# A change to a kernel

A Trainium2 kernel in raw Bass. Each change is traced through the code before it is run; then its result is given, and at the end why.

## The inputs

From the reference program:

~~~python
kernel_name = 'mk_metaformer_d2_conv_nchw128_r4_ab1854'
~~~

The reference program's inputs, by name, type and shape:

~~~text
x: float32 [2, 32, 64, 64]
L0_conv_e0b0c1: float32 [32, 32, 3, 3]
L0_conv_e0b0c2: float32 [32, 32, 3, 3]
L0_conv_e0b1c1: float32 [32, 32, 3, 3]
L0_conv_e0b1c2: float32 [32, 32, 3, 3]
L0_conv_e1b0c1: float32 [32, 32, 3, 3]
L0_conv_e1b0c2: float32 [32, 32, 3, 3]
L0_conv_e1b0ds: float32 [32, 32, 1, 1]
L0_conv_e1b1c1: float32 [32, 32, 3, 3]
L0_conv_e1b1c2: float32 [32, 32, 3, 3]
L0_conv_e2b0c1: float32 [32, 32, 3, 3]
L0_conv_e2b0c2: float32 [32, 32, 3, 3]
L0_conv_e2b0ds: float32 [32, 32, 1, 1]
L0_conv_e2b1c1: float32 [32, 32, 3, 3]
L0_conv_e2b1c2: float32 [32, 32, 3, 3]
L0_conv_dec0w: float32 [32, 32, 2, 2]
L0_conv_dec1w: float32 [32, 32, 2, 2]
L0_ffn_gate_w: float32 [16, 32]
L0_ffn_gate_b: float32 [16]
L0_ffn_weight1: float32 [16, 33, 128]
L0_ffn_weight2: float32 [16, 129, 32]
L1_conv_Wv: float32 [32, 32]
L1_conv_bv: float32 [32]
L1_conv_Wom: float32 [32, 108]
L1_conv_bom: float32 [108]
L1_conv_Wo: float32 [32, 32]
L1_conv_gamma: float32 [32]
L1_conv_beta: float32 [32]
L1_conv_Wc: float32 [32, 32]
L1_ffn_gate_w: float32 [16, 32]
L1_ffn_gate_b: float32 [16]
L1_ffn_weight1: float32 [16, 33, 128]
L1_ffn_weight2: float32 [16, 129, 32]
~~~

## The kernel

This version passes the check below. Parts that the changes do not touch are left out, as marked.

~~~python
import itertools
from contextlib import ExitStack
import numpy as np
import concourse.bass as bass
from concourse import mybir
F32 = mybir.dt.float32
I32 = mybir.dt.int32
ALU = mybir.AluOpType
ACT = mybir.ActivationFunctionType
AX_X = mybir.AxisListType.X
NI, C, HW = 2, 32, 64
R = 4
# ... lines 13 to 15 left out
NQ = COLS // BANK
# ... lines 17 to 20 left out
G, K, CG = 4, 9, 8
SHIFT0 = -65
NSHIFT = 130
SPAN = 8
MAX_SPANS = (NSHIFT + SPAN - 1) // SPAN
MAX_PAIRS = NSHIFT // 2 + 1
MIN_TURNS = 2
NWORD = MAX_PAIRS * G * MAX_SPANS
TOP_SHIFT = NSHIFT - 1
SLOTS = K + 1
TAPS = K * HW
VROWS = HW + SPAN - 1
VN = VROWS * CG
PY = TOP_SHIFT + VROWS
PX = TOP_SHIFT + 6 + 1 + HW
PROW = PY * CG
PLANE = PX * PROW
NSTEPS = NSHIFT - 1
# ... lines 39 to 44 left out
DS = ["e1b0ds", "e2b0ds"]
# ... lines 46 to 49 left out
    at, out = 0, {}
# ... lines 51 to 61 left out
def constants():
# ... lines 63 to 83 left out
    put("half", np.tile(np.eye(2).reshape(1, 4), (128, 1)))
# ... lines 85 to 88 left out
    steps = SHIFT0 + np.arange(NSTEPS)
    low = np.where(steps > SHIFT0, steps, FAR)
    put("steps", np.tile(np.concatenate([low, steps]), (128, 1)))
# ... lines 92 to 96 left out
def tap_lists():
    t = np.zeros(1 << K, np.int64)
    for mask in range(1 << K):
        taps = [k for k in range(K) if mask >> k & 1]
        if len(taps) == K:
            taps = taps[1:]
        taps = taps[::-1]
# ... lines 104 to 110 left out
def metaformer_kernel(nc, x, convw, gate_w, gate_b, w1, w2, w2b, wcat, wo, gamma, beta,
                      wct, consts, tap_table, bias_rows, out):
    with ExitStack() as ctx:
        def sb(name, shape, dt=F32):
            return ctx.enter_context(nc.sbuf_tensor(name, shape, dt))
        def sem(name):
            return ctx.enter_context(nc.semaphore(name))
        planes = nc.dram_tensor("planes", [NI * G * PLANE], F32, kind="Internal").ap()
        X = sb("X", [128, COLS])
# ... lines 120 to 131 left out
        arena = sb("arena", [128, 47300])
        def area(at, n):
            return arena[:, at:at + n]
# ... lines 135 to 143 left out
        def skewed(at, size):
            nb, w = size // R + 1, size + 2
            n = NI * nb * w
            return tuple(area(a, n).rearrange("p (n y x) -> p n y x", n=NI, y=nb) for a in (at, at + n))
# ... lines 148 to 150 left out
        f1s = area(27080, 512).rearrange("p (n y x) -> p n y x", n=NI, y=8)
        mid = area(27592, 512).rearrange("p (n y x) -> p n y x", n=NI, y=8)
# ... lines 153 to 171 left out
        own_pool = area(32400, 64).rearrange("p (j c) -> p j c", j=2)
        own_rep = area(32656, 128).rearrange("p (a c) -> p a c", a=4)
        pool_bd = area(32784, 128).rearrange("p (a n e) -> p a n e", a=4, n=NI)
        hid_in = area(32912, 128)[0:32, :]
        own = area(33040, 72)
# ... lines 177 to 195 stand in the diff
        unit_words = area(45000, G * MAX_SPANS).bitcast(I32)
        reach = area(45068, 2 * G * MAX_SPANS * K).rearrange("p (h g i k) -> p h g i k", h=2, g=G, k=K)
        unit_taps = area(46292, G * MAX_SPANS)
        unit_rows = area(46360, 4 * G * MAX_SPANS).rearrange("p (h t) -> p h t", h=4)
        spread_in = area(43246, 144)[0:72, :].rearrange("p (h j) -> p h j", h=2)
# ... lines 201 to 212 left out
        own_shift = area(46640, SPAN + 4)
# ... lines 214 to 227 left out
        ln_std, ln_rstd, ln_out = sem("ln_std"), sem("ln_rstd"), sem("ln_out")
# ... lines 229 to 247 left out
        d_cols, d_words, words_read = sem("d_cols"), sem("d_words"), sem("words_read")
        pads_zero, z_bank = sem("pads_zero"), sem("z_bank")
        hat_abs, hat_y, hy_ready, ax_ready, first_hats, own_shifts = (
            sem("hat_abs"), sem("hat_y"), sem("hy_ready"), sem("ax_ready"), sem("first_hats"), sem("own_shifts"))
        v_loaded = [sem("v_loaded0"), sem("v_loaded1")]
# ... lines 253 to 258 stand in the diff
            sem("d_varm"))
        d_std, d_sc, d_bn, d_zs, d_wc = sem("d_std"), sem("d_sc"), sem("d_bn"), sem("d_zs"), sem("d_wc")
        stored = sem("stored")
        def bank(t, q):
            return t[:, q * BANK:(q + 1) * BANK]
        def rows_of(t, q):
            return bank(t, q).rearrange("p (b x) -> p b x", x=HW)
        def block_rows(t, q):
            return t[:, :].rearrange("p (b n x) -> p n b x", n=NI, x=HW)[:, q // 2, NY // 2 * (q % 2):NY // 2 * (q % 2) + NY // 2]
        def windows(t, n, y0, ny, step=1, dx=0, w=None):
            w = w or t[0].shape[3] - 2
            x = slice(dx, dx + (w - 1) * step + 1, step)
            return (t[0][:, n, y0:y0 + (ny - 1) * step + 1:step, x],
                    t[1][:, n, y0 + 1:y0 + (ny - 1) * step + 2:step, x])
        CONVS = [("e0b0c1", A[0], A[1], None, None, 64), ("e0b0c2", A[1], A[2], A[0], None, 64),
# ... lines 274 to 278 left out
        CHUNKS, FIRST_CHUNK = [], []
        for i, cv in enumerate(CONVS):
            FIRST_CHUNK.append(len(CHUNKS))
            halves = 2 if cv[5] == 64 else 1
            CHUNKS += [(i, n, cv[5] // R // halves * h, cv[5] // R // halves) for n in range(NI) for h in range(halves)]
        def image_done(i, n):
            return FIRST_CHUNK[i] + (2 * n + 2 if CONVS[i][5] == 64 else n + 1)
        def psum_view(j):
            i, n, y0, ny = CHUNKS[j]
# ... lines 288 to 298 left out
        OM_GROUPS = [(0, 3), (3, 3), (6, 3), (9, 3), (12, 3), (15, 1)]
# ... lines 300 to 310 left out
        def hold(eng, value, lo, hi, reg=None, at_least=None, at_most=None):
            reg = reg or eng.alloc_register(f"held{next(held)}")
            if at_most is None and at_least is None:
                eng.reg_mov(reg, value)
                return eng.snap(reg, min_val=lo, max_val=hi)
            raw_value = scratch_of(eng)
            eng.reg_mov(raw_value, value)
            if at_most is not None:
                eng.reg_alu(reg if at_least is None else raw_value, eng.snap(raw_value), at_most, op=ALU.min)
            if at_least is not None:
                eng.reg_alu(reg, eng.snap(raw_value), at_least, op=ALU.max)
            return eng.snap(reg, min_val=lo, max_val=hi)
# ... lines 323 to 328 left out
        def registers(eng, *names):
            regs = {}
            for name in names:
                regs[name] = eng.alloc_register(name)
                eng.reg_mov(regs[name], 0)
            return regs
        def group_start(eng, g):
            found = []
            for i in (0, 2):
                reg = eng.alloc_register(f"start{next(held)}")
# ... lines 339 to 349 stand in the diff
        def unit_word(eng, regs, at, name="word"):
            return load(eng, regs[name], words, at)
        def row_pairs(eng, word, reg):
            return hold(eng, word >> 16 & 15, 1, SPAN // 2, reg=reg)
        def tap_pairs(eng, word, reg):
            return hold(eng, word >> 12 & 15, 1, 5, reg=reg)
        def next_column(eng, regs, here, ic, nc):
            more = hold(eng, ic + 1 < nc, 0, 1, reg=regs["more"])
            rest = hold(eng, nc * -1 + MAX_SPANS, 0, MAX_SPANS - 1, reg=regs["rest"])
            return hold(eng, here + 1 + rest - more * rest, 0, G * MAX_SPANS, reg=regs["after"])
        UNIT = G * MAX_SPANS
        def following(eng, regs, g, ic, nc, own, after):
            more = hold(eng, ic + 1 < nc, 0, 1, reg=regs["more"]) if g < G - 1 else None
            if g == G - 1:
                return g, own[0], hold(eng, own[1] + ic * SPAN + SPAN, 0, TOP_SHIFT, reg=regs["next_y"], at_most=TOP_SHIFT), ic + 1
            return (hold(eng, more * -1 + (g + 1), g, g + 1, reg=regs["next_g"]),
                    hold(eng, more * (own[0] - after[0]) + after[0], 0, TOP_SHIFT, reg=regs["next_x"]),
                    hold(eng, more * (own[1] + ic * SPAN + SPAN - after[1]) + after[1], 0, TOP_SHIFT, reg=regs["next_y"],
                         at_most=TOP_SHIFT), None)
        def load_ffn(sp, f):
# ... lines 370 to 373 left out
            for n in range(NI):
# ... lines 375 to 377 left out
            sp.dma_start(gb, bass.AP(gate_b.tensor, f * EXP, [[0, 8], [1, EXP], [1, 1]])).then_inc(ffn_in, 16)
# ... lines 379 to 381 left out
        def dcn_sync(sp, l, regs):
# ... lines 383 to 386 left out
            else:
                for b in range(2):
                    sp.wait_ge(v_loaded[b], hold(sp, sp.snap(regs["units"]) * 16, 0, 1 << 20))
                    sp.sem_inc(sp_turn, 1)
            for n in range(NI):
                dst = bass.AP(planes.tensor, n * G * PLANE - SHIFT0 * PROW - SHIFT0 * CG,
                              [[PROW, HW], [PLANE, G], [1, HW * CG]])
                sp.dma_start(dst, VAL4[64 * n:64 * n + 64].rearrange("p g y c -> p g (y c)")).then_inc(d_vst, 16)
            sp.wait_ge(d_vst, 32 * (l + 1))
            sp.wait_ge(d_rng, l + 1)
            def load_rows(b, g, x, y):
                for j in range(2):
                    src = bass.AP(planes.tensor, g * PLANE + x * PROW + y * CG + j * PROW,
                                  [[PROW, HW], [G * PLANE, NI], [1, VN]])
                    sp.dma_start(Vt[64 * j:64 * j + 64, b], src).then_inc(v_loaded[b], 16)
            def weighed(g, ip, ic):
                count = row_pairs(sp, unit_word(sp, regs, ip * UNIT + (ic + g * MAX_SPANS)), regs["rows"])
                sp.reg_add(regs["steps"], regs["steps"], count * 4)
                sp.reg_add(regs["units"], regs["units"], 1)
                sp.wait_ge(m_ready, sp.snap(regs["steps"]))
# ... lines 407 to 409 left out
            sp.reg_add(regs["units"], regs["units"], 2)
            sp.wait_ge(d_cols, l + 1)
            sp.dma_start(words.rearrange("p (i w) -> p i w", w=UNIT), unit_words[0:MAX_PAIRS, :]).then_inc(d_words, 16)
            group += [group_start(sp, g) for g in range(1, G)]
            sp.wait_ge(d_words, 16 * (l + 1))
            for g in range(G):
                xlo, ylo = group[g]
# ... lines 417 to 422 stand in the diff
                            weighed(g, i * 2 + (b - 2), ic)
                            x = hold(sp, xlo + i * 4 + 2 * b, 0, TOP_SHIFT + 6, reg=regs["x"], at_most=TOP_SHIFT + 6)
                            load_rows(b, g, x, y)
                    ng, nx, ny, _ = following(sp, regs, g, ic, nc_, (xlo, ylo), after)
                    for b in range(2):
                        weighed(g, m * 2 + (b - 2), ic)
                        load_rows(b, ng, nx + 2 * b, ny)
            sp.sem_inc(words_read, 1)
        def load_image(eng, n):
            for r in range(R):
                src = bass.AP(x.tensor, n * C * HW * HW + r * HW, [[HW * HW, C], [R * HW, NY], [1, HW]])
                eng.dma_start(X[32 * r:32 * r + 32, n * 1024:(n + 1) * 1024].rearrange("p (y x) -> p y x", x=HW), src)\
                    .then_inc(x_in[n], 16)
        def store(eng, quadrants):
            for q in range(NQ):
                eng.wait_ge(x_upd, 3 * NQ + q + 1)
                n, half = divmod(q, 2)
                for r in quadrants:
                    dst = bass.AP(out.tensor, n * C * HW * HW + half * 8 * R * HW + r * HW,
                                  [[HW * HW, C], [R * HW, 8], [1, HW]])
                    eng.dma_start(dst, bank(X, q)[32 * r:32 * r + 32, :].rearrange("p (y x) -> p y x", x=HW))\
                        .then_inc(stored, 16)
        @block.sync
        def _(sp):
# ... lines 447 to 452 left out
                sp.dma_start(Wcat[rows], wcat).then_inc(small_in, 16)
                sp.dma_start(biases[32 * r:32 * r + 2], bias_rows.rearrange("h (t j) -> h t j", t=3)).then_inc(small_in, 16)
                sp.dma_start(wraw[rows, 0, :], wo).then_inc(small_in, 16)
                sp.dma_start(wraw[rows, 1, :], wct).then_inc(small_in, 16)
            sp.dma_start(tap_lut[:, :], tap_table).then_inc(small_in, 16)
# ... lines 458 to 498 stand in the diff
            pool.wait_ge(x_in[1], 16 * R)
            for r in range(R):
                pool.dma_start(raw[32 * r:32 * r + 32, :], convw).then_inc(raw_in, 16)
            pool.wait_ge(w_zero, 3)
            pool.wait_ge(raw_in, 16 * R)
            made = [0]
            def scaled_copy(dst, src, by):
                if made[0]:
                    pool.wait_ge(w_ready, made[0])
                pool.tensor_scalar(dst, src, by, None, ALU.mult).then_inc(w_ready, 1)
# ... lines 509 to 541 left out
        def banded_act(act):
            act.wait_ge(w_zero, 1)
            act.wait_ge(raw_in, 16 * R)
            for one in BANDS[0]:
                dst, src = band(0, *one)
                act.activation(dst, src, ACT.Copy, scale=BN_S).then_inc(t_ready, 1)
        def banded_dve(dve):
            dve.wait_ge(w_zero, 1)
            dve.wait_ge(raw_in, 16 * R)
            for one in BANDS[1]:
                dst, src = band(1, *one)
                dve.tensor_scalar(dst, src, BN_S, None, ALU.mult).then_inc(t_ready, 1)
# ... lines 554 to 579 left out
        def ln_dve(dve, i, src, ready, dst, after=None, beside=None):
# ... lines 581 to 593 left out
            for q in range(NQ):
                dve.wait_ge(ln_wide, NQ * i + q + 1)
                dve.tensor_tensor(dst(q), rows_of(XCt, q), rows_of(psA, q), ALU.mult).then_inc(ln_out, 1)
# ... lines 597 to 603 left out
        def unet_pe(pe):
# ... lines 605 to 611 left out
            for j, (i, n, y0, ny) in enumerate(CHUNKS):
                name, src, _, res, ds_src, size = CONVS[i]
# ... lines 614 to 653 left out
            for q in range(NQ):
                n, half = divmod(q, 2)
# ... lines 656 to 667 left out
        def unet_act(act):
            for q in range(NQ):
                n, half = divmod(q, 2)
                y0 = 8 * half
                u = bank(U, q).rearrange("p (y x) -> p y x", x=HW)
                act.wait_ge(ln_out, q + 1)
# ... lines 674 to 676 left out
            for j, (i, n, y0, ny) in enumerate(CHUNKS):
# ... lines 678 to 680 left out
                act.activation(top[TOP, n, y0:y0 + ny, 1:size + 1], ps[TOP], ACT.Relu).then_inc(evac_top, 1)
                act.activation(top[LAST, n, y0 + 1:y0 + ny + 1, 1:size + 1], ps[LAST], ACT.Relu).then_inc(evac_top, 1)
        def x0_below(dve):
            def after(q):
# ... lines 685 to 687 left out
                for qq in (q - 1, q):
                    y0 = 8 * (qq % 2)
                    u = bank(U, qq).rearrange("p (y x) -> p y x", x=HW)
                    dve.wait_ge(ln_out, qq + 1)
# ... lines 692 to 694 left out
        def unet_dve(dve):
            for j, (i, n, y0, ny) in enumerate(CHUNKS):
# ... lines 697 to 712 left out
                if 6 <= i <= 7:
                    q = 2 * (i - 6) + n
                    m, y = q // 2, q % 2 * 8
                    dst = bank(X, q).rearrange("p (y x) -> p y x", x=HW)
                    for rows, dy in ((TOP, 0), (LAST, 1)):
                        dve.scalar_tensor_tensor(out=dst[rows], in0=A[0][0][rows, m, y + dy:y + dy + 8, 1:65], scalar=BN_S,
                                                 in1=dst[rows], op0=ALU.mult, op1=ALU.add).then_inc(f0_added, 1)
# ... lines 720 to 726 left out
            for q in range(NQ):
                dve.wait_ge(up_sum, NI + q + 1)
# ... lines 729 to 751 left out
        def ffn_pe(pe, f):
# ... lines 753 to 758 left out
            for pr in range(NQ):
                pe.wait_ge(ln_out, NQ * (1 if f == 0 else 3) + pr + 1)
# ... lines 761 to 828 left out
        def ffn_act(act, f):
# ... lines 830 to 837 left out
            act.activation(Ee[:, 0:TOK], LG, ACT.Exp, bias=nmax, accum_out=esum).then_inc(f_exp, 1)
            act.wait_ge(f_chosen, 2 * f + 2)
            act.activation(cexp, chosen, ACT.Exp, bias=nmax).then_inc(f_cexp, 1)
# ... lines 841 to 849 left out
        def ffn_dve(dve, f):
# ... lines 851 to 853 left out
            dve.tensor_tensor(Gh.rearrange("p h (a e) -> p h a e", a=2),
                              graw.rearrange("p (h a e) -> p h a e", h=1, a=1).broadcast_to([128, 2, 2, EXP]),
                              const("half").rearrange("p (h a e) -> p h a e", h=2, e=1).broadcast_to(
                                  [128, 2, 2, EXP]), ALU.mult).then_inc(f_gw, 1)
            dve.memset(Ee[:, TOK:TOK + 8], 0.0).then_inc(f_one, 1)
            dve.wait_ge(f_lg, f + 1)
            dve.tensor_scalar(LG.rearrange(by_token, b=4, r=R),
                              psA.rearrange("p (r b x) -> p b r x", r=R, x=HW)[:, 0:4], gb, None, ALU.add).then_inc(f_lgs, 1)
# ... lines 862 to 864 left out
            dve.tensor_tensor(spread.rearrange("p (q j) -> p q j", q=4),
                              top8.rearrange("p (q j) -> p q j", q=1).broadcast_to([128, 4, 8]),
                              const("quarter").rearrange("p (q j) -> p q j", j=1).broadcast_to([128, 4, 8]),
                              ALU.mult).then_inc(f_ex, 1)
# ... lines 869 to 878 left out
            dve.tensor_scalar(nmax, back_ps[:, 32:33], -1.0, None, ALU.mult).then_inc(f_max, 1)
            dve.tensor_tensor(picked.rearrange("p (q j) -> p q j", q=4),
                              back_ps[:, 0:32].rearrange("p (q j) -> p q j", q=4),
                              const("quarter").rearrange("p (q j) -> p q j", j=1).broadcast_to([128, 4, 8]),
                              ALU.mult).then_inc(f_msk, 1)
# ... lines 884 to 886 left out
            dve.tensor_scalar(drop, keep, -1.0, -LOW, ALU.add, ALU.mult).then_inc(f_msk, 1)
            dve.tensor_tensor(chosen, keep, top8, ALU.mult).then_inc(f_chosen, 1)
# ... lines 889 to 903 left out
            dve.tensor_tensor(own_pool, T1[:, 0:64].rearrange("p (j c) -> p j c", j=2),
                              const("parity").rearrange("p (j c) -> p j c", c=1).broadcast_to([128, 2, C]),
                              ALU.mult).then_inc(f_own, 1)
# ... lines 907 to 910 left out
            dve.tensor_scalar(own_rep, own_sum.rearrange("p (a c) -> p a c", a=1).broadcast_to([128, 4, C]), rden, None,
                              ALU.mult).then_inc(f_rep, 1)
            dve.wait_ge(f_spread, f + 1)
            dve.tensor_tensor(pool_bd,
                              T0[:, 0:32].rearrange("p (a n e) -> p a n e", a=1, n=NI).broadcast_to([128, 4, NI, EXP]),
                              own[:, 8:72].rearrange("p (a n e) -> p a n e", a=4, n=1).broadcast_to(
                                  [128, 4, NI, EXP]), ALU.mult).then_inc(f_bd, 1)
# ... lines 918 to 931 left out
        def om_out(i, r):
            y0, ny = OM_GROUPS[i]
# ... lines 934 to 937 left out
        def dcn_pe(pe, l, regs):
# ... lines 939 to 941 left out
            for i, (y0, ny) in enumerate(OM_GROUPS):
                q = 3 if i == 0 else 4
                if l == 0:
                    pe.wait_ge(ln_out, 2 * NQ + q)
# ... lines 946 to 980 left out
            if l == 0:
                pe.sem_inc(w_sum, LEAD)
                pe.sem_inc(acc_sum, LEAD)
            pe.wait_ge(d_words, 16 * (l + 1))
            def sums(b, next_at):
                word = pe.snap(regs["word"], min_val=0, max_val=(1 << 23) - 1)
# ... lines 987 to 992 left out
                with pe.Fori(0, pairs):
                    for i, h in itertools.product(range(2), range(2)):
                        pe.wait_ge(p_ready, pe.snap(regs["taps"]) + (2 * i + h + 1))
                        pe.sem_inc(pe_turn, 1)
# ... lines 997 to 1005 left out
            def accumulate(g, b):
                with pe.Fori(0, pe.snap(regs[f"rows{b}"], min_val=1, max_val=SPAN // 2)):
                    for i, h in itertools.product(range(2), range(2)):
                        pe.wait_ge(m_ready, pe.snap(regs["steps"]) + (2 * i + h + 1))
# ... lines 1010 to 1013 left out
            for g in range(G):
                m, nc_ = group_counts(pe, g)
                with pe.Fori(0, nc_) as ic:
                    here = ic + g * MAX_SPANS
                    after = next_column(pe, regs, here, ic, nc_)
# ... lines 1019 to 1024 left out
                    sums(1, after)
# ... lines 1026 to 1044 left out
                    pe.matmul(bank(psA, q), Wc_bd[:, :], bank(Zt, q), start=True, stop=True).then_inc(d_wc, 1)
        def val_out(k):
            return (VAL.rearrange("p (n b x) -> p b n x", n=NI, b=NY)[:, 4 * k:4 * k + 4],
                    bank(psA, k).rearrange("p (b n x) -> p b n x", b=4, n=NI))
        def smp_out(g):
            return (SMP.rearrange("p (y g c) -> p g y c", g=G, c=CG)[:, g],
# ... lines 1051 to 1057 stand in the diff
                    for dst, src in om_out(i, r):
                        act.activation(dst, src, ACT.Copy).then_inc(d_act, 1)
            planes_of = OM.rearrange("p j y -> p (j y)")
            def shift_at(at):
                return lambda i: const("shift")[:, bass.ds(at + i, 1)]
            def own_at(at):
                return lambda i: own_shift[:, at + i:at + i + 1]
            def hats(dst, src, column, done):
                n = dst.shape[1]
                for i in range(n):
                    act.activation(dst[:, i], src, ACT.Abs, bias=column(i)).then_inc(hat_abs, 1)
                act.reg_add(regs["abses"], regs["abses"], n)
                act.wait_ge(hat_abs, act.snap(regs["abses"]))
                if done is not ax_ready:
                    act.sem_inc(act_turn, 1)
                act.activation(dst, dst, ACT.Relu, bias=1.0, scale=-1.0).then_inc(done, 1)
# ... lines 1074 to 1088 stand in the diff
            for b in range(2):
                pair_hats(b, 0, own_at(SPAN + 2 * b))
            act.wait_ge(d_rng, l + 1)
            group = [group_start(act, g) for g in range(G)]
            act.wait_ge(d_words, 16 * (l + 1))
# ... lines 1094 to 1114 stand in the diff
                act.activation(dst, src, ACT.Copy).then_inc(d_smp, 1)
            act.wait_ge(words_read, l + 1)
            for k in range(1, NQ, 2):
                act.wait_ge(d_turn, NQ * l + k + 1)
                dst, src = val_out(k)
                act.activation(dst, src, ACT.Copy).then_inc(d_val, 1)
            act.wait_ge(d_varm, l + 1)
            act.wait_ge(d_dev, 3 * l + 3)
            act.activation(small[:, 11:12], T1[:, 0:1], ACT.Sqrt, bias=const("eps5")).then_inc(d_std, 1)
            act.wait_ge(d_sc, 4 * l + 4)
            for q in range(NQ):
                if l == 0:
                    act.activation(block_rows(T2, q), rows_of(psA, q), ACT.Relu, bias=small[:, 14:15],
                                   scale=small[:, 13:14]).then_inc(d_bn, 1)
                else:
                    act.activation(bank(Zt, q), bank(psA, q), ACT.Identity, bias=small[:, 14:15],
                                   scale=small[:, 13:14]).then_inc(d_bn, 1)
        def dcn_dve(dve, l, regs):
            if l == 0:
                dve.wait_ge(small_in, 16 * (4 * R + 3))
                rs = const("rowsel")
                for w, i in ((Wo_bd, 0), (Wc_bd, 1)):
                    dve.tensor_tensor(w[:, :].rearrange("p (r c) -> p r c", r=R),
# ... lines 1138 to 1144 stand in the diff
                dve.memset(ax_pad, 0.0).then_inc(pads_zero, 1)
                dve.memset(zero_bank, 0.0).then_inc(z_bank, 1)
                dve.sem_inc(hy_ready, 1)
            else:
                dve.wait_ge(hy_ready, dve.snap(regs["due"]) + 1)
                dve.sem_inc(dve_turn, 1)
                dve.wait_ge(ax_ready, dve.snap(regs["hats"]))
                dve.sem_inc(dve_turn, 1)
                for b in range(2):
                    dve.wait_ge(v_loaded[b], dve.snap(regs["loads"]))
                    dve.sem_inc(dve_turn, 1)
            for i in range(NOM):
                dve.wait_ge(d_om, NOM * l + i + 1)
                for r in (2, 3):
                    for dst, src in om_out(i, r):
                        dve.tensor_copy(dst, src).then_inc(d_dve, 1)
# ... lines 1161 to 1175 left out
                step(dve.tensor_scalar(step_cmp[:, h], const("steps", 72)[:, NSTEPS * h:NSTEPS * (h + 1)],
                                       extreme[0:72, h:h + 1], None, ALU.is_le))
# ... lines 1178 to 1236 left out
            step(dve.tensor_scalar(last, last, float(SPAN), 0.0, ALU.min, ALU.max))
            step(dve.tensor_scalar(unit_taps, unit_taps, 2048.0, 4096.0, ALU.add, ALU.max))
            settle()
            step(dve.tensor_scalar(first, first, float(SPAN - 1), None, ALU.min))
# ... lines 1241 to 1248 left out
            step(dve.tensor_scalar(last, count, -2.0, float(SPAN), ALU.mult, ALU.add))
            step(dve.scalar_tensor_tensor(out=unit_taps, in0=count, scalar=65536.0, in1=unit_taps, op0=ALU.mult, op1=ALU.add))
# ... lines 1251 to 1253 left out
            dve.scalar_tensor_tensor(out=unit_words, in0=first, scalar=1048576.0, in1=unit_taps, op0=ALU.mult,
                                     op1=ALU.add).then_inc(d_cols, 1)
            def held_in(name, top, low=0):
                return dve.snap(regs[name], min_val=low, max_val=top)
            def fetch_list(b, word):
                dve.reg_alu(regs["taken"], regs[word], 511, op=ALU.bitwise_and)
                dve.reg_load(regs[f"list{b}"], tap_lut[0:1, bass.ds(held_in("taken", 511), 1)])
            def count_pairs(b):
                dve.reg_alu(regs["taken"], regs[f"word{b}"], 12, op=ALU.logical_shift_right)
                dve.reg_alu(regs[f"pairs{b}"], regs["taken"], 15, op=ALU.bitwise_and)
            def first_tap(b):
                dve.reg_alu(regs["first"], regs[f"list{b}"], 15, op=ALU.bitwise_and)
# ... lines 1266 to 1275 stand in the diff
            step(ins)
            dve.wait_ge(d_words, 16 * (l + 1))
            for b in range(2):
                unit_word(dve, regs, UNIT * b, f"word{b}")
                fetch_list(b, f"word{b}")
                count_pairs(b)
            dve.reg_mov(regs["here"], 0)
# ... lines 1283 to 1286 left out
            def weights(b, rows_at, beside=None, at=None):
                first_tap(b)
                dve.reg_add(regs["hats"], regs["hats"], 1)
                dve.wait_ge(ax_ready, dve.snap(regs["hats"]))
                dve.sem_inc(dve_turn, 1)
                with dve.Fori(0, held_in(f"pairs{b}", 5, 1)):
                    for i, h in itertools.product(range(2), range(2)):
                        if h == 0:
                            slot = held_in("second", 16 * K) * (HW // 16) if i else held_in("first", K - 1) * HW
                        along_y = hys[i][:, bass.ds(rows_at, HY)].rearrange("p (s t) -> p s t", s=SPAN)[:, :, bass.ds(slot, HW)]
                        along_x = axs[i][:, b, h:h + 1, bass.ds(slot, HW)]
                        dve.tensor_tensor(Pt[:, i, h].rearrange("p (s y) -> p s y", s=SPAN), along_y,
                                          along_x.broadcast_to([128, SPAN, HW]), ALU.mult)\
# ... lines 1300 to 1309 left out
                        dve.reg_add(regs["slots"], regs["slots"], 1)
            def weigh(b):
                dve.reg_alu(regs["taken"], regs[f"word{b}"], 16, op=ALU.logical_shift_right)
                dve.reg_alu(regs["bound"], regs["taken"], 15, op=ALU.bitwise_and)
                dve.reg_alu(regs["step"], regs[f"word{b}"], 20, op=ALU.logical_shift_right)
                dve.sem_inc(rows_begun, 1)
                dve.wait_ge(v_loaded[b], dve.snap(regs["loads"]) + (32 - 16 * b))
                dve.reg_add(regs["loads"], regs["loads"], 16)
                with dve.Fori(0, held_in("bound", SPAN // 2, 1)):
                    s = held_in("step", SPAN - 2)
                    for i, h in itertools.product(range(2), range(2)):
                        w = psA[:, bass.ds((s + i) * HW + (1024 * b + BANK * h), HW)]
                        v = Vt[:, b, h, bass.ds((s + i) * CG, HW * CG)]
                        dve.tensor_tensor(Mt[:, i, h].rearrange("p (y c) -> p y c", c=CG), v.rearrange("p (y c) -> p y c", c=CG),
                                          w.rearrange("p (y c) -> p y c", c=1).broadcast_to([128, HW, CG]), ALU.mult)\
                            .wait_op(acc_sum, regs["steps"], "sem-ge").then_inc(m_ready, 1)
                        if (i, h) == (0, 1):
                            fetch_list(b, "coming")
                        elif (i, h) == (1, 0):
                            dve.reg_mov(regs[f"word{b}"], regs["coming"])
                            count_pairs(b)
                        dve.reg_add(regs["steps"], regs["steps"], 1)
                    dve.reg_add(regs["step"], regs["step"], 2)
            def next_at():
                return dve.snap(regs["at"], min_val=0, max_val=NWORD - 1)
            for g in range(G):
# ... lines 1336 to 1342 stand in the diff
                    dve.wait_ge(hy_ready, dve.snap(regs["due"]) + 1)
                    dve.sem_inc(dve_turn, 1)
                    weights(0, rows_at, columns)
                    after = dve.snap(regs["after"], min_val=0, max_val=G * MAX_SPANS)
                    with dve.Fori(1, m):
                        weights(1, rows_at, at=next_at())
                        weigh(0)
                        dve.reg_add(regs["at"], regs["at"], UNIT)
                        weights(0, rows_at, at=next_at())
                        weigh(1)
                        dve.reg_add(regs["at"], regs["at"], UNIT)
                    weights(1, rows_at, at=after)
                    weigh(0)
# ... lines 1356 to 1363 stand in the diff
            for g in range(0, G, 2):
                dst, src = smp_out(g)
                dve.tensor_copy(dst, src).then_inc(d_smp, 1)
            dve.wait_ge(words_read, l + 1)
            for k in range(0, NQ, 2):
                dve.wait_ge(d_turn, NQ * l + k + 1)
                dst, src = val_out(k)
                dve.tensor_copy(dst, src).then_inc(d_val, 1)
# ... lines 1372 to 1379 left out
            dve.tensor_tensor(small[:, 12:13], small[:, 12:13], small[:, 12:13], ALU.mult).then_inc(d_dev, 1)
# ... lines 1381 to 1386 left out
            dve.tensor_tensor(small[:, 13:14], small[:, 13:14], vecs[:, 0:1], ALU.mult).then_inc(d_sc, 1)
            dve.wait_ge(d_sc, 4 * l + 2)
            dve.tensor_tensor(small[:, 15:16], T0[:, 0:1], small[:, 13:14], ALU.mult).then_inc(d_sc, 1)
# ... lines 1390 to 1401 left out
        def _(pe):
            pe.wait_ge(ln_cst_in, 16)
            regs = registers(pe, "taps", "steps", "word", "pairs", "rows0", "rows1", "more", "rest", "after")
# ... lines 1405 to 1410 left out
            for l in range(2):
                dcn_pe(pe, l, regs)
            ln_pe(pe, 3, X, x_updated(2))
            ffn_pe(pe, 1)
        @block.scalar
# ... lines 1416 to 1422 stand in the diff
            unet_act(act)
            act.wait_ge(cst_in, 16)
            ln_act(act, 1, "eps5")
            ffn_act(act, 0)
            ln_act(act, 2, "eps6")
# ... lines 1428 to 1433 left out
        def _(dve):
            dve.memset(biases[:, :, :], 0.0).then_inc(biases_zero, 1)
            dve.wait_ge(ln_cst_in, 16)
            regs = registers(dve, "slots", "steps", "hats", "due", "rows_at", "here", "at", "rest", "loads", "word0", "word1", "list0", "list1", "pairs0",
                             "pairs1", "first", "second", "taken", "coming", "step", "bound", "more", "after", "next_g")
# ... lines 1439 to 1444 left out
            ln_dve(dve, 0, X, x_loaded, lambda q: rows_of(U, q), after=x0_below(dve), beside=banded_dve)
# ... lines 1446 to 1450 left out
            dve.reg_mov(regs["slots"], 1)
            dve.reg_mov(regs["steps"], 1)
# ... lines 1453 to 1456 left out
def prepare(inputs):
# ... lines 1458 to 1461 left out
    ds = np.stack([a("L0_conv_" + n)[:, :, 0, 0] for n in DS]).transpose(2, 0, 1).reshape(C, 64)
# ... lines 1463 to 1465 left out
    def planes(t):
        n = t.shape[0]
        off = t[:, :, 0:18].reshape(n, G, 3, 3, 2).transpose(0, 4, 1, 3, 2)
        mask = t[:, :, 18:27].reshape(n, 1, G, 3, 3).transpose(0, 1, 2, 4, 3)
# ... lines 1470 to 1472 left out
    bias = np.concatenate([planes(bom)[0], a("L1_conv_bv")])
# ... lines 1474 to 1502 left out
~~~

## The check

Each version is built for the chip and then run in the instruction-level simulator with its race detector on. The run must end, and the outputs must be finite and agree with the reference within bounds. A version can fail by a data race, a semaphore race, a deadlock, NaN or inf, wrong values, a read of memory that it has not written, or a refusal by the build. The simulator fills memory that was never written with NaN and refuses most reads of bytes that still belong to an earlier tile.

## Change 1, to the kernel above

~~~diff
--- before.py
+++ after.py
@@ -177,19 +177,22 @@
         OM = area(0, 108 * HW).rearrange("p (j y) -> p j y", y=HW)
         VAL4 = area(6912, 2048).rearrange("p (g y c) -> p g y c", g=G, c=CG)
         SMP = area(6912, 2048)
-        HY = SPAN * SLOTS * HW
-        hy = area(8960, 2 * HY)
+        ROW = SLOTS * HW
+        HY = SPAN * ROW
+        THIRD = 31288 - 8960
+        hy = area(8960, THIRD + HY + HW)
+        third_hy = area(31288, HY + HW)
         PAD = 0
         ax = area(19200, 4 * SLOTS * HW).rearrange("p (b j t) -> p b j t", b=2, j=2)
-        hys = [area(8960 + at, 2 * HY) for at in (HW, 0)]
+        hys = [area(8960 + at, THIRD + HY) for at in (HW, 0)]
         axs = [area(19200 + at, 4 * SLOTS * HW).rearrange("p (b j t) -> p b j t", b=2, j=2) for at in (HW, 0)]
         SHT = U
         T2 = area(25344, COLS)
         VAL = area(27392, COLS)
         Zt = area(29440, COLS)
-        Pt = area(34680, 2048).rearrange("p (i h t) -> p i h t", i=2, h=2)
-        Mt = area(36728, 2048).rearrange("p (i h t) -> p i h t", i=2, h=2)
-        Vt = area(40824, 2 * NI * VN).rearrange("p (b n t) -> p b n t", b=2, n=NI)
+        Pt = area(36472, 2048).rearrange("p (i h t) -> p i h t", i=2, h=2)
+        Mt = area(38520, 2048).rearrange("p (i h t) -> p i h t", i=2, h=2)
+        Vt = area(40568, 2 * NI * VN).rearrange("p (b n t) -> p b n t", b=2, n=NI)
         seen = area(43100, 144)
         tally = area(43244, 2)
         words = area(26800, NWORD)[0:1, :].bitcast(I32)
@@ -253,6 +256,7 @@
         p_ready, w_sum, m_ready, acc_sum, pe_turn = (sem("p_ready"), sem("w_sum"),
                                                                sem("m_ready"), sem("acc_sum"), sem("pe_turn"))
         act_turn, dve_turn, sp_turn = sem("act_turn"), sem("dve_turn"), sem("sp_turn")
+        hat_b, mask_done, third_zero = sem("hat_b"), sem("mask_done"), sem("third_zero")
         rows_begun, pool_turn = sem("rows_begun"), sem("pool_turn")
         d_smp, d_turn, d_val, d_wo, d_st, d_agg, d_mean, d_dev, d_varm = (
             sem("d_smp"), sem("d_turn"), sem("d_val"), sem("d_wo"), sem("d_st"), sem("d_agg"), sem("d_mean"), sem("d_dev"),
@@ -339,11 +343,18 @@
                 eng.reg_load(reg, ranges[0:1, 4 * g + i:4 * g + i + 1])
                 found.append(eng.snap(reg, min_val=0, max_val=TOP_SHIFT))
             return found
-        def group_counts(eng, g):
+        def group_counts(eng, g, rows=False):
             reg = eng.alloc_register(f"counts{next(held)}")
             eng.reg_load(reg, counts[0:1, g:g + 1])
             both = eng.snap(reg, min_val=4 * MIN_TURNS + 1024 * SPAN, max_val=NSHIFT + 4 + 1024 * (NSHIFT + SPAN))
-            return hold(eng, (both & 1023) >> 2, MIN_TURNS, MAX_PAIRS // 2), hold(eng, both >> 13, 1, MAX_SPANS)
+            turns, chunks = hold(eng, (both & 1023) >> 2, MIN_TURNS, MAX_PAIRS // 2), hold(eng, both >> 13, 1, MAX_SPANS)
+            return (turns, chunks) if not rows else (turns, chunks, hold(eng, (both >> 10) - (2 * SPAN - 2), 0, NSHIFT + SPAN))
+        def rows_behind(eng, g, ic, yrows):
+            return hold(eng, yrows - ic * SPAN, 2, SPAN, reg=None, at_least=2, at_most=SPAN)
+        def first_rows(g):
+            return g % 2 * HY
+        def rows_of_chunk(eng, g, ic, regs, name):
+            return hold(eng, (ic & 1) * (THIRD - first_rows(g)) + first_rows(g), 0, THIRD, reg=regs[name])
         def load(eng, reg, table, at):
             eng.reg_load(reg, table[0:1, bass.ds(at, 1)])
             return eng.snap(reg, min_val=0, max_val=(1 << 31) - 1)
@@ -417,6 +428,7 @@
                 after = group[g + 1] if g < G - 1 else None
                 m, nc_ = group_counts(sp, g)
                 with sp.Fori(0, nc_) as ic:
+                    sp.reg_add(regs["spans"], regs["spans"], 1)
                     y = hold(sp, ylo + ic * SPAN, 0, TOP_SHIFT, at_most=TOP_SHIFT)
                     with sp.Fori(1, m) as i:
                         for b in range(2):
@@ -458,41 +470,60 @@
             sp.dma_start(vecs[:, 0:1], bass.AP(gamma.tensor, 0, [[0, R], [1, C], [1, 1]])).then_inc(small_in, 16)
             sp.dma_start(vecs[:, 1:2], bass.AP(beta.tensor, 0, [[0, R], [1, C], [1, 1]])).then_inc(small_in, 16)
             load_ffn(sp, 0)
-            regs = registers(sp, "steps", "units", "word", "rows", "more", "next_g", "next_x", "next_y", "x")
+            regs = registers(sp, "spans", "steps", "units", "word", "rows", "more", "next_g", "next_x", "next_y", "x")
             for l in range(2):
                 dcn_sync(sp, l, regs)
+            sp.wait_ge(hy_ready, hold(sp, sp.snap(regs["spans"]) + 1, 1, 1 << 12))
+            sp.sem_inc(sp_turn, 1)
             load_ffn(sp, 1)
             store(sp, (0, 1))
             sp.wait_ge(stored, 16 * R * NQ)
         def dcn_pool(pool, l, regs):
             planes_of = OM.rearrange("p j y -> p (j y)")
+            if l == 0:
+                pool.wait_ge(ln_out, 3 * NQ)
+                pool.memset(third_hy, 0.0).then_inc(third_zero, 1)
             pool.wait_ge(d_words, 16 * (l + 1))
+            if l == 0:
+                pool.wait_ge(third_zero, 1)
             for g in range(G):
-                m, nc_ = group_counts(pool, g)
-                with pool.Fori(0, nc_) as ic:
-                    to = hold(pool, (pool.snap(regs["spans"]) + 1 & 1) * HY, 0, HY)
-                    if g < G - 1:
-                        more = hold(pool, ic + 1 < nc_, 0, 1, reg=regs["more"])
-                        ng = hold(pool, more * -1 + (g + 1), g, g + 1, reg=regs["next_g"])
-                    else:
-                        ng = g
-                    mask = planes_of[:, bass.ds((ng + 2 * G) * TAPS, TAPS)].rearrange("p (s t) -> p s t", s=1)
+                m, nc_, yrows = group_counts(pool, g, rows=True)
+                def mask(ng):
+                    return planes_of[:, (ng + 2 * G) * TAPS:(ng + 2 * G + 1) * TAPS].rearrange("p (s t) -> p s t", s=1)
+                if g < G - 1:
                     begun = pool.snap(regs["units"])
                     for k in range(4):
                         first = hold(pool, m * 2 + (k - 4), 1, 2 * MAX_PAIRS, reg=regs["turns"], at_least=min(k + 1, 3))
                         pool.wait_ge(rows_begun, begun + first)
                         pool.sem_inc(pool_turn, 1)
                         if k % 2 == 0:
-                            pool.wait_ge(hat_y, pool.snap(regs["spans"]) * 2 + (1 + k // 2))
-                            pool.sem_inc(pool_turn, 1)
+                            pool.wait_ge(hat_y, 2 * ((G - 1) * l + g) + 1 + k // 2)
                         for s in range(2 * k, 2 * k + 2):
-                            h = hy[:, bass.ds(to + s * (SLOTS * HW), SLOTS * HW)].rearrange("p (s t) -> p s t", s=1)[:, :, HW:HW + TAPS]
-                            pool.tensor_tensor(h, h, mask, ALU.mult).then_inc(hy_ready, 1)
-                    pool.reg_add(regs["units"], begun, m * 2)
-                    pool.reg_add(regs["spans"], regs["spans"], 1)
+                            at = first_rows(g + 1) + s * ROW
+                            h = hy[:, at:at + ROW].rearrange("p (s t) -> p s t", s=1)[:, :, HW:HW + TAPS]
+                            pool.tensor_tensor(h, h, mask(g + 1), ALU.mult).then_inc(mask_done, 1)
+                    pool.reg_add(regs["masks"], regs["masks"], SPAN)
+                with pool.Fori(0, nc_) as ic:
+                    rows = rows_behind(pool, g, ic, yrows)
+                    to = rows_of_chunk(pool, g, ic + 1, regs, "to")
+                    pool.reg_mov(regs["at"], to)
+                    pool.reg_add(regs["units"], regs["units"], m * 2)
+                    pool.wait_ge(rows_begun, hold(pool, pool.snap(regs["units"]) - 1, 1, 1 << 20, reg=regs["turns"], at_least=1))
+                    pool.sem_inc(pool_turn, 1)
+                    with pool.Fori(0, rows):
+                        pool.reg_add(regs["hats"], regs["hats"], 1)
+                        pool.wait_ge(hat_b, pool.snap(regs["hats"]))
+                        pool.sem_inc(pool_turn, 1)
+                        at = pool.snap(regs["at"], min_val=0, max_val=THIRD + HY - ROW)
+                        h = hy[:, bass.ds(at, ROW)].rearrange("p (s t) -> p s t", s=1)[:, :, HW:HW + TAPS]
+                        pool.tensor_tensor(h, h, mask(g), ALU.mult).then_inc(mask_done, 1)
+                        pool.reg_add(regs["at"], regs["at"], ROW)
+                        pool.reg_add(regs["masks"], regs["masks"], 1)
+                    pool.wait_ge(mask_done, pool.snap(regs["masks"]))
+                    pool.sem_inc(hy_ready, 1)
         @block.gpsimd
         def _(pool):
-            regs = registers(pool, "units", "spans", "more", "next_g", "turns")
+            regs = registers(pool, "units", "masks", "hats", "to", "at", "turns")
             pool.memset(Tw, 0.0).then_inc(w_zero, 1)
             pool.memset(area(7616, 896), 0.0).then_inc(w_zero, 1)
             pool.memset(Dw, 0.0).then_inc(w_zero, 1)
@@ -1051,7 +1082,7 @@
                     acc_bank(g).rearrange("p (y c) -> p y c", c=CG))
         def dcn_act(act, l, regs):
             if l > 0:
-                act.wait_ge(hy_ready, hold(act, act.snap(regs["spans"]) * SPAN + 1, 1, 1 << 12))
+                act.wait_ge(hy_ready, hold(act, act.snap(regs["spans"]) + 1, 1, 1 << 12))
             for i in range(NOM):
                 act.wait_ge(d_om, NOM * l + i + 1)
                 for r in (0, 1):
@@ -1074,15 +1105,27 @@
             def pair_hats(b, g, column):
                 hats(ax[:, b, :, HW:HW + TAPS], planes_of[:, bass.ds(g * TAPS, TAPS)], column, ax_ready)
             def row_hats(to, g, column, s0, n, done):
-                dst = hy[:, bass.ds(to + s0 * (SLOTS * HW), n * SLOTS * HW)].rearrange("p (s t) -> p s t", s=n)
+                dst = hy[:, to + s0 * ROW:to + (s0 + n) * ROW].rearrange("p (s t) -> p s t", s=n)
                 hats(dst[:, :, HW:HW + TAPS], planes_of[:, bass.ds(g * TAPS + G * TAPS, TAPS)], column, done)
+            def row_behind(g, s):
+                at = act.snap(regs["at"], min_val=0, max_val=THIRD + HY - ROW)
+                dst = hy[:, bass.ds(at, ROW)].rearrange("p (s t) -> p s t", s=1)[:, :, HW:HW + TAPS]
+                y = hold(act, act.snap(regs["y"]) + s, 0, TOP_SHIFT + SPAN, reg=regs["next_y"], at_most=TOP_SHIFT + SPAN)
+                act.activation(dst[:, 0], planes_of[:, (g + G) * TAPS:(g + G + 1) * TAPS], ACT.Abs, bias=shift_at(y)(0)).then_inc(hat_abs, 1)
+                act.reg_add(regs["abses"], regs["abses"], 1)
+                act.wait_ge(hat_abs, act.snap(regs["abses"]))
+                act.sem_inc(act_turn, 1)
+                act.activation(dst, dst, ACT.Relu, bias=1.0, scale=-1.0).then_inc(hat_b, 1)
+                act.reg_add(regs["at"], regs["at"], ROW)
             def multiplied(g, ip, ic):
                 word = unit_word(act, regs, ip * UNIT + (ic + g * MAX_SPANS))
                 act.reg_add(regs["steps"], regs["steps"], row_pairs(act, word, regs["rows"]) * 4)
                 act.reg_add(regs["taps"], regs["taps"], tap_pairs(act, word, regs["rows"]) * 4)
                 act.wait_ge(p_ready, act.snap(regs["taps"]))
                 act.sem_inc(act_turn, 1)
-            to = hold(act, (act.snap(regs["spans"]) & 1) * HY, 0, HY)
+            to = first_rows(0)
+            if l == 0:
+                act.wait_ge(third_zero, 1)
             act.wait_ge(own_shifts, 2 * (l + 1))
             for k in range(4):
                 row_hats(to, 0, own_at(2 * k), 2 * k, 2, first_hats)
@@ -1094,21 +1137,38 @@
             for g in range(G):
                 xlo, ylo = group[g]
                 after = group[g + 1] if g < G - 1 else None
-                m, nc_ = group_counts(act, g)
+                m, nc_, yrows = group_counts(act, g, rows=True)
+                if g > 0:
+                    act.wait_ge(hy_ready, hold(act, act.snap(regs["spans"]) + 1, 1, 1 << 12))
+                    act.sem_inc(act_turn, 1)
+                if 0 < g < G - 1:
+                    act.wait_ge(m_ready, hold(act, act.snap(regs["weighed"]), 1, 1 << 20, at_least=1))
+                    act.sem_inc(act_turn, 1)
+                if g < G - 1:
+                    for half in range(2):
+                        s0, n = SPAN // 2 * half, SPAN // 2
+                        row_hats(first_rows(g + 1), g + 1, shift_at(after[1] + s0), s0, n, hat_y)
                 with act.Fori(0, nc_) as ic:
                     act.reg_add(regs["spans"], regs["spans"], 1)
-                    to = hold(act, (act.snap(regs["spans"]) & 1) * HY, 0, HY)
-                    ng, nx, ny, _ = following(act, regs, g, ic, nc_, (xlo, ylo), after)
-                    for half in range(2):
-                        row_hats(to, ng, shift_at(ny + SPAN // 2 * half), SPAN // 2 * half, SPAN // 2, hat_y)
+                    to = rows_of_chunk(act, g, ic + 1, regs, "to")
+                    rows = rows_behind(act, g, ic, yrows)
+                    act.reg_mov(regs["y"], ylo + ic * SPAN + SPAN)
+                    ng, nx, _, _ = following(act, regs, g, ic, nc_, (xlo, ylo), after)
                     with act.Fori(1, m) as i:
                         for b in range(2):
                             x = hold(act, xlo + i * 4 + 2 * b, 0, TOP_SHIFT + 6, reg=regs["x"], at_most=TOP_SHIFT + 6)
                             multiplied(g, i * 2 + (b - 2), ic)
                             pair_hats(b, g, shift_at(x))
+                    act.reg_mov(regs["at"], to)
+                    with act.Fori(0, rows) as s:
+                        row_behind(g, s)
                     for b in range(2):
                         multiplied(g, m * 2 + (b - 2), ic)
                         pair_hats(b, ng, shift_at(nx + 2 * b))
+                    weighed = act.snap(regs["weighed"], min_val=0, max_val=1 << 20)
+                    steps = act.snap(regs["steps"], min_val=0, max_val=1 << 20)
+                    even = hold(act, (ic & 1) * -1 + 1, 0, 1, reg=regs["even"])
+                    act.reg_mov(regs["weighed"], even * (steps - weighed) + weighed)
             act.wait_ge(acc_sum, act.snap(regs["steps"]) + LEAD)
             for g in range(1, G, 2):
                 dst, src = smp_out(g)
@@ -1138,7 +1198,7 @@
                                       wraw[:, i, :].rearrange("p (r c) -> p r c", r=1).broadcast_to([128, R, C]),
                                       rs.rearrange("p (r c) -> p r c", c=1).broadcast_to([128, R, C]),
                                       ALU.mult).then_inc(bd_ready, 1)
-                hy_pad = hy.rearrange("p (s k y) -> p s k y", k=SLOTS, y=HW)[:, :, PAD, :]
+                hy_pad = area(8960, 2 * HY).rearrange("p (s k y) -> p s k y", k=SLOTS, y=HW)[:, :, PAD, :]
                 ax_pad = ax.rearrange("p b j (k y) -> p (b j) k y", k=SLOTS)[:, :, PAD, :]
                 dve.wait_ge(ln_out, 3 * NQ)
                 dve.memset(hy_pad, 0.0).then_inc(pads_zero, 1)
@@ -1266,10 +1326,10 @@
             def second_tap(b):
                 dve.reg_alu(regs["second"], regs[f"list{b}"], 240, op=ALU.bitwise_and)
             masks = OM.rearrange("p j y -> p (j y)")[:, 2 * G * TAPS:2 * G * TAPS + TAPS]
-            to = dve.snap(regs["rows_at"], min_val=0, max_val=HY)
             chunks = []
             for k in range(4):
-                h = hy[:, bass.ds(to + k * (HY // 4), HY // 4)].rearrange("p (s t) -> p s t", s=2)[:, :, HW:HW + TAPS]
+                at = first_rows(0) + 2 * k * ROW
+                h = hy[:, at:at + 2 * ROW].rearrange("p (s t) -> p s t", s=2)[:, :, HW:HW + TAPS]
                 dve.wait_ge(first_hats, 4 * l + k + 1)
                 ins = dve.tensor_tensor(h, h, masks.rearrange("p (s t) -> p s t", s=1).broadcast_to([128, 2, TAPS]), ALU.mult)
                 chunks += [group_counts(dve, g) for g in ((0,), (1,), (2, 3), ())[k]]
@@ -1336,7 +1396,7 @@
                 m, nc_ = chunks[g]
                 with dve.Fori(0, nc_) as ic:
                     here = dve.snap(regs["here"], min_val=0, max_val=G * MAX_SPANS - 1)
-                    rows_at = dve.snap(regs["rows_at"], min_val=0, max_val=HY)
+                    rows_at = rows_of_chunk(dve, g, ic, regs, "rows_at")
                     def columns():
                         next_column(dve, regs, here, ic, nc_)
                         dve.reg_mov(regs["at"], here + 2 * UNIT)
@@ -1356,8 +1416,7 @@
                     unit_word(dve, regs, after + UNIT, "coming")
                     weigh(1)
                     dve.reg_mov(regs["here"], after)
-                    dve.reg_mov(regs["rows_at"], rows_at * -1 + HY)
-                    dve.reg_add(regs["due"], regs["due"], SPAN)
+                    dve.reg_add(regs["due"], regs["due"], 1)
             dve.reg_add(regs["hats"], regs["hats"], 2)
             dve.reg_add(regs["loads"], regs["loads"], 32)
             dve.wait_ge(acc_sum, dve.snap(regs["steps"]) + (LEAD - 1))
@@ -1416,7 +1475,7 @@
         def _(act):
             load_image(act, 1)
             act.wait_ge(ln_cst_in, 16)
-            regs = registers(act, "abses", "taps", "steps", "spans", "word", "rows", "more", "next_g", "next_x", "next_y", "x")
+            regs = registers(act, "abses", "to", "at", "y", "even", "weighed", "taps", "steps", "spans", "word", "rows", "more", "next_g", "next_x", "next_y", "x")
             act.activation(small[:, 0:1], const("eps5"), ACT.Sqrt)
             ln_act(act, 0, "eps6")
             banded_act(act)
~~~

### Trace

1. Hunks in order.
- Layout: `ROW` = 640, `HY` = 5120, `THIRD` = 22328; `hy` widens to arena 8960..36472; `third_hy` is 31288..36472; `Pt` moves to 36472, `Mt` to 38520, `Vt` to 40568.
- New semaphores `hat_b`, `mask_done`, `third_zero`.
- `group_counts(rows=True)`, `rows_behind`, `first_rows`, `rows_of_chunk`.
- SP counts `spans` and waits on `hy_ready` before `load_ffn(sp, 1)`.
- `dcn_pool`: zeroes `third_hy`, masks the next group's first rows, then per chunk the rows behind, one `hy_ready` increment per chunk.
- `dcn_act`: `row_behind`, waits on `hy_ready`, `m_ready`, `third_zero`.
- `dcn_dve`: static `hy_pad`, `rows_at` from `rows_of_chunk`, `due` steps by 1.

2. Layout. `VN` = 71·8 = 568, so `Vt` has 2·2·568 = 2272 words and ends at 42840, below `seen` at 43100. `Pt` ends at 38520, `Mt` at 40568. The arena keeps 47300 words. `hys[0]` ends at 9024+27448 = 36472, and `rows_at` ≤ 22328 plus 5120 fits its 27448 words. The largest `bass.ds(at, ROW)` ends at 22328+5120, inside `hy`.

3. Does `third_hy` collide with live data? `Zt` starts at 29440 with `COLS` words. `T2` 25344, `VAL` 27392 and `Zt` 29440 are 2048 apart, and `x` per partition is 2·1024, so `COLS` = 2048 and `Zt` ends at 31488. `third_hy` begins at 31288: 200 words are shared, 31288..31488. That covers the pad slot of row 0 (31288..31352) and tap columns 31352..31488.

4. Who writes the shared words, and when? The Pool memset runs only under `if l == 0`. In layer 0 ACT evacuates to `block_rows(T2, q)`; only in layer 1 does it write `bank(Zt, q)`, after `act.wait_ge(d_sc, 4 * l + 4)`, when the chunk loops of ACT, PE and DVE are over. PE reads `bank(Zt, q)` in `pe.matmul(bank(psA, q), Wc_bd[:, :], bank(Zt, q), ...)`. The semaphores `d_bn`, `d_zs`, `d_wc` show a further step, but lines 1026 to 1044 and 1390 to 1401 are left out, so whether `Zt` is written in layer 0 is not settled by the printed lines. If it is, the pad slot of row 0 holds non-zero data in layer 1, and `weights` reads it through `held_in("second", 16 * K) * (HW // 16)` at slot 0. It is multiplied by `axs[1]` at slot 0, whose pad `ax_pad` is zero, so finite data gives 0. The layer-1 write into `Zt` follows `act.wait_ge(acc_sum, ...)` and the DVE chain to `d_sc`. The last Pool writes into the third buffer are considered in step 8.

5. FFN areas. `own_pool` (32400) to `own` (33112) lie inside `third_hy`. FFN 0 ends before the third layer norm completes, and `pool.wait_ge(ln_out, 3 * NQ)` stands before the memset. `load_ffn(sp, 1)` is held by `sp.wait_ge(hy_ready, spans + 1)`, the final total. That closes the DMA side.

6. Buffer rotation. `rows_of_chunk` gives `first_rows(g)` for even `ic` and `THIRD` for odd. Group 0: chunk 0 reads 0, chunk 1 reads 22328, chunk 2 reads 0; group 1 uses 5120 and 22328. In chunk `ic`, ACT writes the buffer of `ic + 1`, which DVE last read, if at all, in the chunk before or an earlier one. With m ≥ 2, `multiplied(g, 0, ic)` waits on `p_ready` for unit 0 of chunk `ic`, which DVE issues after every `weights` of the previous chunk; VectorE is a strict FIFO queue by the Trainium skill's page "PSUM — Partial Sum Buffer", and the increment sits on the product itself. Pool's earlier masking of that buffer is covered since DVE waited on `hy_ready` for chunk `ic`. At the last chunk the write goes to `THIRD` or `first_rows(g)`, never `first_rows(g + 1)`.

7. Row count. `rows` = clamp(`yrows` − 8·ic, 2, 8) with `yrows` = R − 14, R = `both >> 10`, chunks = R >> 3. If R = span + 7, chunk `ic + 1` needs span − 8(ic+1) = R − 15 − 8ic rows; `rows` is one more, which covers a paired last row. With span + 8 the need is R − 16 − 8ic. For R = 24: ic 0 gives 8, ic 1 gives 2, ic 2 gives 2. The stated minimum 1024·8 fits both forms; the producing lines 1178 to 1236 are left out. Rows not rewritten hold the memset zeros or older finite hats, and `weights` reads all 8 rows. `first_rows` buffers are fully written before first use, so no unwritten read arises.

8. `hy_ready` count. DVE adds 1 at l = 0; Pool adds 1 per chunk after `pool.wait_ge(mask_done, masks)`. DVE at global chunk j waits for j + 1. Are the static masks included? `masks` gains 8 before the chunk loop, so the increment of chunk 0 of g covers `first_rows(g + 1)`. At layer end ACT waits only at l > 0 for `spans + 1`; after layer 1 the final Pool masks may touch 31352..31488 when the last group has an odd chunk count. Pool starts them once `rows_begun` reaches total − 1. ACT's `Zt` write comes after waits on DVE and PE, and no printed line ties those to the last `mask_done`: in layer 1 DVE has no closing `hy_ready` wait, and SP's wait comes after `words_read`. Pool's read-modify-write of row 0 of `THIRD` and ACT's `bank(Zt, 3)` write (30976..31488) are then unordered. With `nc_` = 1 for g = 3, ic + 1 = 1 is odd and `to` = `THIRD`, row 0. With an even count `to` = 5120 and the pair does not arise.

9. Is any indirect order present? PE reading `Zt` and ACT writing it depend on `acc_sum`, `d_smp`, `d_turn`, `words_read`. `sp.sem_inc(words_read, 1)` is inside `dcn_sync`, before the `hy_ready` wait. Pool increments only `mask_done`, `hy_ready`, `pool_turn`; `mask_done` has no waiter but Pool. The edge is missing in the printed lines.

10. Deadlock check. Pool's static section waits `rows_begun` up to begun + 2m − 1 and `hat_y` 2(3l+g)+1, +2; ACT gives two `hat_y` per g < 3, matching. DVE reaches those `weigh` calls in chunk 0 needing no `hy_ready` beyond the previous one. `weigh` of unit 2m − 2 needs no `row_behind`. ACT's `m_ready` wait uses an earlier `steps` value, already produced. `hat_b` grows by one per row on both sides. No cycle appears.

11. Semaphore ordering. The single `hy_ready` increments are paced: Pool's increment j+1 follows `rows_begun`, which follows DVE's wait j. ACT's wait at g > 0 for `spans + 1` precedes its `hat_b`, which gates the next increment. `act.wait_ge(hat_abs, ...)` in `row_behind` is followed by `act_turn`. Pool's `hat_b` wait for value k can be overtaken by ACT's increments, all from one engine in order.

12. Weighing. Counts, bounds and rotation close. The open fault is the 200-word overlap of `third_hy` with `Zt`: Pool's last mask of row 0 against ACT's layer-1 write of bank 3, with no semaphore between them, present when the last group has an odd chunk count. A wrong value from the same overlap ranks second. The forecast is a data race.

Verdict before the run: it fails with a data race (chance of passing: 38 in 100).

### Result

The version failed with a data race.

~~~text
RaceCondition: Single-core race (core 0)
WRITE(arena) without proper synchronization with prior op WRITE(arena) which is Pool instruction #108, but this WRITE is only synchronized with Pool instructions through #107.
Prior Instruction I-3649 :  PL TensorTensor out=[dt.float32@arena_set:R[Pool_tmp_3654][[47300, 128], [1, 576]]] in=[dt.float32@arena_set:R[Pool_tmp_3654][[47300, 128], [1, 576]], dt.float32@arena_set+6336:[[47300, 128], [1, 576]]] op=AluOpType.mult  update:S[mask_done]++1
Current Instruction I-13047 : ACT Activation out=[dt.float32@arena_set+30976:[[47300, 128], [1, 512]]] in=[dt.float32@psA_set+1536:[[2048, 128], [1, 512]], dt.float32@small_set+14:[[16, 128], [1, 1]], dt.float32@small_set+13:[[16, 128], [1, 1]], 0] func=ActivationFunctionType.Identity  update:S[d_bn]++1
~~~

## Trying a fix

Steps 8 and 9 found it. Pool's `TensorTensor` I-3649 (#108, mask at 6336, so g = 3) updates only `mask_done`; ACT's I-13047 writes `bank(Zt, 3)` at 30976, synchronized through #107. ACT needs the final `hy_ready` total before layer 1's `Zt` writes.

~~~diff
--- before.py
+++ after.py
@@ -1183,4 +1183,6 @@
             act.activation(small[:, 11:12], T1[:, 0:1], ACT.Sqrt, bias=const("eps5")).then_inc(d_std, 1)
             act.wait_ge(d_sc, 4 * l + 4)
+            if l > 0:
+                act.wait_ge(hy_ready, hold(act, act.snap(regs["spans"]) + 1, 1, 1 << 12, reg=regs["next_y"]))
             for q in range(NQ):
                 if l == 0:
~~~

After both layers `spans` holds every chunk, and `hy_ready` ends at `spans` + 1. Pool's last increment follows its wait for all of `mask_done`, so ACT's writes come after I-3649. Its `rows_begun` and `hat_b` inputs precede this point, so no cycle forms, and no later increment exists to race. `next_y` is reused, so `hold` calls no `alloc_register`. A later fault in the left-out FFN areas is the remaining risk; a pass is likely. Chance of passing: 86 in 100.

The patched version ran through, but was refused by a rule of the check.

~~~text
negative_wait: it waits on a semaphore against a negative constant, or a register that may be negative, for which a chip waits for ever: leave such a wait out: ['Activation_Activation_next_y_snap_13049']
loaded_wait: it waits on a semaphore against a value that is loaded from memory and that nothing bounds; a chip waits for ever on a negative one: load it with value_load(min_val=, max_val=), which asserts them, or wait against max(value, 0): ['Activation_Activation_next_y_snap_13049']
~~~

### A second try, on top of the first

The first try's cause stands: the race is gone and the version ran through. Its patch fell short in the register it chose. The message names `Activation_Activation_next_y_snap_13049`, the value on which the added wait rests. `regs["next_y"]` also receives row positions built from `ylo`, which `group_start` loads with `reg_load` from `ranges`; `row_behind` and `following` put them there. Reusing it likely let the check take the wait's value for a loaded, possibly negative one, although the number written for this wait is only `spans` + 1, a count from 0. The repair can keep the wait and hold its value apart from loaded rows. `hold` without `reg` allocates a fresh register, the form that the printed `hy_ready` waits of `dcn_act` already use.

~~~diff
--- before.py
+++ after.py
@@ -1184,5 +1184,5 @@
             act.wait_ge(d_sc, 4 * l + 4)
             if l > 0:
-                act.wait_ge(hy_ready, hold(act, act.snap(regs["spans"]) + 1, 1, 1 << 12, reg=regs["next_y"]))
+                act.wait_ge(hy_ready, hold(act, act.snap(regs["spans"]) + 1, 1, 1 << 12), )
             for q in range(NQ):
                 if l == 0:
~~~

The wait keeps its threshold, place and order, so Pool's last masks still precede ACT's `Zt` writes. Its register now receives only `spans` + 1, which is positive and comes from no load, so both refusals should vanish, as they are absent for the same expression at the start of `dcn_act`. The new cost is one more ACT register; if the build runs short of them it could refuse, which seems unlikely beside the many that `hold` already allocates. Chance of passing: 92 in 100.

The patched version passed the check.

The run confirms that the wait on the final `hy_ready` total removes the race and that the fresh register satisfies the rule; it does not show how the check traced `next_y`, and the patched version was not run on a chip. The second try alone changes only the register: the first try's wait already had the value `spans` + 1, so the fresh register only meets the check's rule, and the wait itself is the cure. In layer 1 ACT now writes `Zt` only after Pool's last increment of `hy_ready`. The patch gives up the overlap in time of ACT's `Zt` writes with Pool's last masks and keeps the new layout.

## Why change 1 failed

Two writes to the same bytes from different engines need a semaphore chain. The Trainium skill's page "Trainium Architecture — The Big Picture" says that engines are ordered only by semaphores, so on a chip a late mask could corrupt `Zt` (not run). Before the change addresses kept these two writes apart: `hy` ended at 19200 and `Zt` starts at 29440.

The first try showed a second rule: the check refuses a wait whose value may be negative or is loaded and unbounded.

The trace in hindsight. Step 8 decided it, building on the overlap from step 3, and named both writes of the message. One statement is false: step 9's "Pool increments only `mask_done`, `hy_ready`, `pool_turn`". `dcn_pool` also increments `third_zero`, once at l = 0, which orders nothing here. Step 10's "already produced" is also too strong: when a group's last chunk is an even one, `weighed` includes that chunk's last `weigh`, and the `hy_ready` wait before it implies only that `rows_begun` reached one less than the total, so the `m_ready` wait can still hold ACT. The second fault that step 12 ranked, a wrong value from the shared words, did not show: the patched version keeps the overlap and agrees with the reference in the simulator. Steps 4, 5 and 7 rested on left-out lines, as did step 6's claim that `p_ready` rides on the product.

To carry over. When a change carves a new buffer out of a shared arena, add up its end points against every other area, used before or after it. For each overlap, check that the later access is ordered, directly or through a chain of semaphores, after the last conflicting access to the shared bytes, including surplus work done in a loop's last trip.
